# A change to a kernel

A Trainium2 kernel in raw Bass for eight cores. Each change is traced through the code before it is run; then its result is given, and at the end why.

## The inputs

From the reference program:

~~~python
kernel_name = 'mk_cond_resid_d2_seqx_r2_c8b920'
_drawn_inputs = setup_inputs
def setup_inputs(seed: int=0):
    np.random.seed(seed)
    _w = jnp.asarray
    def _rec_inputs():
        import jax
        import jax.numpy as jnp
        _rk = jax.random.key(seed)
        x = 7.22e-05 + 1 * jax.random.normal(jax.random.fold_in(_rk, 1), (8, 512, 1024), jnp.float32)
        _lenS = 512 - jax.random.randint(jax.random.fold_in(_rk, 7), (8,), 0, max(1, 512 // 4) + 1, jnp.int32)
        _lenS2 = 512 - jax.random.randint(jax.random.fold_in(_rk, 8), (8,), 0, max(1, 512 // 4) + 1, jnp.int32)
        cond_2048 = jax.random.bernoulli(jax.random.fold_in(_rk, 11), 0.5063, (8, 1024)).astype(jnp.float32)
        return (x, cond_2048)
    x, cond_2048 = _rec_inputs()
    def _L0_cond_setup():
        import jax, jax.numpy as jnp
        import numpy as np
        NH = 8
        NEG = -1e+30
        key = jax.random.key(seed)
        k1, k2, k3, k4 = jax.random.split(key, 4)
        B, D, T = (4, 512, 1024)
        x = jax.random.normal(k1, (B, D, T), dtype=jnp.float32)
        mask = jax.random.randint(k2, (B, T), 0, 2).astype(jnp.float32)
        lim = float(np.sqrt(6.0 / (D + D)))
        Wq = jax.random.uniform(k3, (D, D), dtype=jnp.float32, minval=-lim, maxval=lim)
        Wo = jax.random.uniform(k4, (D, D), dtype=jnp.float32, minval=-lim, maxval=lim)
        return {'x': x, 'mask': mask, 'Wq': Wq, 'Wo': Wo}
    _L0_cond_all = _L0_cond_setup()
    _L0_cond_in = {k: v for k, v in _L0_cond_all.items() if k in ('Wq', 'Wo')}
    del _L0_cond_all
    def _L1_cond_setup():
        import jax, jax.numpy as jnp
        import numpy as np
        key = jax.random.key(seed)
        k1, k2 = jax.random.split(key)
        B, T, C, K = (4, 2048, 1024, 4)
        x = jax.random.normal(k1, (B, T, C), dtype=jnp.float32)
        w = jax.random.normal(k2, (K, 1, C), dtype=jnp.float32) * 0.1
        return {'x': x, 'w': w}
    _L1_cond_all = _L1_cond_setup()
    _L1_cond_in = {k: v for k, v in _L1_cond_all.items() if k in ()}
    del _L1_cond_all
    return {'x': x, 'cond_2048': cond_2048, 'L0_cond_Wq': _L0_cond_in['Wq'], 'L0_cond_Wo': _L0_cond_in['Wo']}
def setup_inputs(seed=0):
    import zlib
    import numpy as np
    out = dict(_drawn_inputs(seed))
    spreads = {}
    factors = {}
    for name, (base, spread) in spreads.items():
        noise = np.random.default_rng([zlib.crc32(name.encode()), seed]).standard_normal(out[name].shape)
        drawn = base * np.exp(spread * noise) if base else spread * noise
        out[name] = jnp.asarray(drawn.astype(out[name].dtype))
    for name, factor in factors.items():
        out[name] = (out[name] * factor).astype(out[name].dtype)
    return out
~~~

## The kernel

This version passes the check below. Parts that the changes do not touch are left out, as marked.

~~~python
from contextlib import ExitStack
import concourse.bass as bass
from concourse import mybir
F32, F32R, F16, I32 = mybir.dt.float32, mybir.dt.float32r, mybir.dt.float16, mybir.dt.int32
ALU, ACT, AX = mybir.AluOpType, mybir.ActivationFunctionType, mybir.AxisListType
CORES, D, T, HEADS, TAPS = 8, 512, 1024, 8, 8
P = 128
DK = D // HEADS
DC = D // P
PAIRS = HEADS // 2
TT = T // P
SCALE = DK ** -0.5
NEG = -1e30
PAD = TAPS - 1
ROW = PAD + D + TAPS
BANK = 512
SHORT = 576
NT, UNITS = 5, 2 * PAIRS
WIDE, HALF = NT * P, SHORT // 2
BATCHES = (0, 1), (2, 3), (4,)
VALUE_TILES = (0, 1, 2), (3, 4)
PROBS = 6
X_PAIR, O_BANK, N_BANK = 4, 6, 7
PIECES = 4 * (((1, 1, 1), (1, 1, 1), (0, 0)),) + 2 * (((1, 0, 1), (1, 0, 1), (0, 0)),) + \
# ... lines 25 to 40 stand in the diff
MEAN_BANK = 6
LAG = 2
DEN_STEP = 2
SHIFT_SPOT = 1, 1
FULL_CONV_STEPS = (2,) * 8
PRODUCT_BUFFERS = 3
FULL_VECTOR_SPOTS = (PAIRS + 1, 0, 1), (PAIRS + 2, 0, 0), (PAIRS + 2, 4, 1)
S0, S1, X0, X1, O, N = SLOTS = range(6)
class Memory:
    pass
class Plan:
    def __init__(self, blocks):
        self.half, self.blocks = T // 2, blocks
        self.nt, self.wide = TT, T
        self.nq = max(b - a for a, b in blocks)
        self.units = [(qb, p) for qb in range(len(blocks)) for p in range(PAIRS)]
        self.n_p, self.n_s = 3, 2
        nt, units = self.nt, range(len(self.units))
        self.use, self.count, self.turn = {}, [0] * len(SLOTS), 0
        for i in range(nt):
            self._add(("T", i), (S0, S1, X0, X1)[i % 4])
        for key in self.opening():
            if key[0] == "M":
                self._add(key, (S0, S1)[self.pieces(key[1]).index(key[2]) % 2])
            elif key[0] != "MQ":
                self._add(key)
        self.beside = self._beside()
        self.steps = [(u, i) for u in units for i in range(nt)]
        for u in units:
            for i in range(nt):
                self._add(("S", u, i), (S0, S1)[(u * nt + i) % 2])
                for key in self.side(u, i):
                    self._add(key)
            self._add(("O", u), O)
        for n, j in enumerate(self.late_tiles()):
            self._add(("W", j), (S0, S1, X0)[n % 3])
        self._add(("DEN", units[-1]))
        self._add(("RB", units[-1]))
        self.conv_vector = self.early_tiles() + self.late_tiles()
        self.conv_ops = [(j, what) for j in self.conv_vector for what in ["add"] + list(range(TAPS))]
        self.conv_index = {op: n for n, op in enumerate(self.conv_ops)}
        self.conv_by, n = {}, 0
        for u in units:
            for i in range(nt):
                for key in self.side(u, i):
                    if key[0] == "W" and key[1] in self.conv_vector and key[3] == PAIRS:
                        n = max(n, self.conv_index[key[1], "add"] + 1)
                limit = min(m for m, (_, what) in enumerate(self.conv_ops) if what == "add" and m >= n)
                n = self.conv_by[u, i] = min(n + FULL_CONV_STEPS[u], limit)
        self.extras = list(range(nt))
    def _add(self, key, slot=None):
        if key[0] in ("DEN", "RB", "MB"):
            slot = N
        elif slot is None:
            slot = (X0, X1)[self.turn % 2]
            self.turn += 1
        if key[0] == "W":
            key = key[:2]
        self.use[key] = (slot, self.count[slot])
        self.count[slot] += 1
# ... lines 101 to 110 left out
    def opening(self):
        maxima, following = ([("M", u, piece) for piece in self.pieces(u)] for u in range(2))
        part = len(following) // 3
        n = len(maxima) // 2
        return ([("Q", 0, 0), ("Q", 0, 1)] + maxima[:2] + [("Q", 1, 0)] + maxima[2:n + 1]
                + maxima[n + 1:] + [("Q", 1, 1), ("V", 0, 0), ("V", 0, 1), ("SH", 0, 0), ("SH", 0, 1),
                                    ("Q", 2, 0)] + following[:part] + [("MQ",), ("V", 1, 0)]
                + following[part:2 * part] + [("MB",), ("Q", 2, 1), ("V", 1, 1)] + following[2 * part:])
    def _beside(self):
        nt, units = self.nt, range(len(self.units))
        beside = {(u, i, late): [] for u in units for i in range(nt) for late in range(2)}
        for u in units[1:]:
            beside[u, DEN_STEP, 1].append(("DEN", u - 1))
            beside[u, DEN_STEP + 1, 1].append(("RB", u - 1))
        for u in units[1:]:
            pieces, spots = self.pieces(u), self.maxima_spots(u)
            for n, piece in enumerate(pieces if u > 1 else []):
                beside[spots[n * len(spots) // len(pieces)]].append(("M", u, piece))
            for hh in range(2):
                beside[(u - 1, *SHIFT_SPOT)].append(("SH", u, hh))
        for a in range(2):
            for p in range(2, PAIRS):
                beside[p - 2, nt - 2 + a, 0].append(("V", p, a))
            beside[0, nt - 2 + a, 0].append(("Q", PAIRS - 1, a))
        for j, spot in zip(self.early_tiles(), FULL_VECTOR_SPOTS):
            beside[spot].append(("W", j, 0, PAIRS))
# ... lines 137 to 139 left out
        before = [(at - 1, nt - 1, 1)] if at > 0 else []
# ... lines 141 to 159 left out
    def summed(self, u, i):
# ... lines 161 to 167 left out
    def conv_end(self, j):
        return self.conv_index[j, TAPS - 1] + 1
# ... lines 170 to 180 left out
def gather(nc, pool, m, group):
    for j in range(*GROUPS[group]):
        nc.gpsimd.indirect_dma_start(m.xg[:, j, PAD:ROW], None, m.x_rows,
# ... lines 184 to 207 left out
def setup_pool(nc, pool, m):
# ... lines 209 to 218 left out
    nc.gpsimd.memset(m.ones[:], 1.0)
    nc.gpsimd.memset(m.xg[:, :, 0:PAD], 0.0).then_inc(m.shapes_ready, 1)
# ... lines 221 to 233 left out
def mean_values(nc, pe, m):
    pe.wait_ge(m.rows_summed, TT - 1)
    pe.wait_ge(m.shapes_ready, 3)
    for c in range(DC):
        last = nc.tensor.matmul(m.mean_sums[:, c:c + 1], m.mean_row[:, c * P:(c + 1) * P], m.ones[:, 0:1],
# ... lines 239 to 246 left out
def idle_products(nc, m, count):
    for n in range(count):
        nc.tensor.matmul(m.banks[O_BANK][:, :], m.ones_h[:], m.order_h[:, 0:BANK], start=True, stop=True)
def setup_tensor(nc, pe, m):
    pos = m.banks[7][:, 0:TT + 1]
# ... lines 252 to 255 left out
        last = nc.tensor.matmul(pos[:, j + 1:TT + 1], m.ones_h[:], m.mask_wide[:, j:j + 1].to_broadcast([P, TT - j]),
                                start=False, stop=True, skip_group_check=True)
    last.then_inc(m.counted, 1)
    pe.wait_ge(m.tokens_ready, 1)
    for group in range(len(GROUPS) - 1):
        if group > 1:
            pe.wait_ge(m.indices, group - 1)
        search(nc, pe, m, group, m.banks[FOUND_BANKS[group]])
# ... lines 264 to 273 left out
def setup_vector(nc, dve, m, r):
    pos = m.banks[7]
# ... lines 276 to 288 left out
    for hh in range(2):
        last = nc.vector.memset(f32(r.pick[hh * DK:hh * DK + 1, :]), 1.0)
# ... lines 291 to 312 left out
    take_indices(nc, dve, m, 0, m.banks[FOUND_BANKS[0]]).then_inc(m.indices, 1)
    for group in range(1, len(GROUPS) - 1):
        choose(nc, dve, m, group)
        take_indices(nc, dve, m, group, m.banks[FOUND_BANKS[group]]).then_inc(m.indices, 1)
def sum_rows(nc, pool, m, tiles):
    for j in tiles:
# ... lines 319 to 321 left out
        if j:
            total = m.xg[:, 0, PAD:PAD + D] if j == 1 else m.mean_row[:]
            nc.gpsimd.tensor_tensor(m.mean_row[:], total, m.xg[:, j, PAD:PAD + D], ALU.add).then_inc(m.rows_summed, 1)
def low_of_wo(nc, pool, m):
    pool.wait_ge(m.wo_high, 1)
    for c in range(DC):
        last = nc.gpsimd.tensor_tensor(m.wo_lo[:, c, :], m.wo_t[:, c, :], f32(m.wo_hi[:, c, :]), ALU.subtract)
# ... lines 329 to 334 left out
def path_memory(nc, plan):
    r = Memory()
    nq = plan.nq
    with ExitStack() as ctx:
# ... lines 339 to 341 left out
        r.q_parts = sb("q_parts", [P, PAIRS, 2, T], F32R)
        r.shift, r.ones_r = sb("shift", [P, 2, BANK], F32R), sb("ones_r", [P, P], F32R)
        r.v = sb("v", [P, PAIRS, T])
        r.prob = sb("prob", [P, plan.n_p, 2, nq])
        r.prob_sum = sb("prob_sum", [P, plan.n_s, 2, nq])
        r.recip = sb("recip", [P, TT])
        r.raw = sb("raw", [P, 2, nq])
# ... lines 349 to 351 left out
def tensor_program(nc, pe, m, r, plan):
    nt, half = plan.nt, plan.half
    last_unit = len(plan.units) - 1
    def claim(key):
        wait(pe, m.free[plan.slot(key)], plan.before(key))
        return m.psum[plan.slot(key)]
# ... lines 358 to 361 left out
    def transpose_rows(i):
        claim(("T", i))
# ... lines 364 to 366 left out
        for c in range(DC):
            last = nc.tensor.matmul(s[:, c * P:(c + 1) * P], m.xg[:, i, PAD + c * P:PAD + (c + 1) * P],
                                    m.diag[:, i, :], start=True, stop=True)
        filled(last, ("T", i))
    def project(p, a):
        q = claim(("Q", p, a))
# ... lines 373 to 386 left out
    def values(p, a):
        v = claim(("V", p, a))
        projected(p)
        for n, i in enumerate(plan.value_tiles(a)):
            for part in (1, 0):
                last = nc.tensor.matmul(v[:, n * P:(n + 1) * P], r.q_parts[:, p, part, i * P:(i + 1) * P],
                                        m.ident_r[:], start=part == 1, stop=part == 0)
        filled(last, ("V", p, a))
    def maxima(u, piece):
        p, (i, a, heads) = plan.units[u][1], piece
        s = claim(("M", u, piece))
        pe.wait_ge(m.q_high, 2 * (p + 1))
        for hh in heads:
            rows = slice(hh * DK, (hh + 1) * DK)
            high = r.q_parts[rows, p, 1, :]
# ... lines 402 to 404 left out
    def shift(u, hh):
        s = claim(("SH", u, hh))
# ... lines 407 to 413 left out
    def scores(u, i):
# ... lines 415 to 420 left out
        s = claim(("S", u, i))
        keys, queries = slice(i * P, (i + 1) * P), slice(q0, q1)
        for n in range(4):
            for hh in range(2):
                rows = slice(hh * DK, (hh + 1) * DK)
                low, high = r.q_parts[rows, p, 0, :], r.q_parts[rows, p, 1, :]
                w, x = ((high[:, keys], high[:, queries]), (low[:, keys], high[:, queries]),
                        (high[:, keys], low[:, queries]),
                        (r.ones_r[rows, :], r.shift[rows, u % 2, 0:q1 - q0]))[n]
                last = nc.tensor.matmul(s[:, hh, 0:q1 - q0], w, x, start=n == 0, stop=n == 3)
        filled(last, ("S", u, i))
    def context(u, i):
        qb, p = plan.units[u]
        nq = plan.blocks[qb][1] - plan.blocks[qb][0]
# ... lines 435 to 441 left out
        for hh in range(2):
            last = nc.tensor.matmul(m.psum[O][hh * DK:(hh + 1) * DK, 0:nq],
                                    r.v[:, p, i * P + hh * DK:i * P + (hh + 1) * DK],
                                    r.prob[:, (u * nt + i) % plan.n_p, hh, 0:nq], start=i == 0, stop=i == nt - 1)
        last.then_inc(m.contexts, 1)
    def denominators(u):
        s = claim(("DEN", u))
        pe.wait_ge(m.summed, plan.summed(u, nt - 1))
        n = len(plan.tiles(u))
        for t in range(2 * n):
            hh, i = divmod(t, n)
            last = nc.tensor.matmul(s[:, t:t + 1], r.prob_sum[:, u % plan.n_s, hh, i * P:(i + 1) * P],
                                    m.ones[:, 0:1], start=True, stop=True)
        filled(last, ("DEN", u))
    def spread(u):
        nq = plan.width(u)
        s = claim(("RB", u))
        pe.wait_ge(m.free[N], plan.after(("DEN", u)))
        n = len(plan.tiles(u))
        for i in range(n):
            cols = min(P, nq - i * P)
            for hh in range(2):
                last = nc.tensor.matmul(s[hh * DK:(hh + 1) * DK, i * P:i * P + cols],
                                        r.recip[:, hh * n + i:hh * n + i + 1].to_broadcast([P, DK]),
                                        m.ident[:, 0:cols], start=True, stop=True)
        filled(last, ("RB", u))
    def output_rows(j, pairs):
        if pairs[0] == 0:
            claim(("W", j))
        w = bank(("W", j))
        for c in pairs:
            for n, (ct, wo) in enumerate(((r.xt_hi, m.wo_hi), (r.xt_lo, m.wo_hi), (r.xt_hi, m.wo_lo))):
                last = nc.tensor.matmul(w, ct[:, c, j * P:(j + 1) * P], wo[:, c, :],
                                        start=c == 0 and n == 0, stop=c == PAIRS - 1 and n == 2)
        if pairs[-1] == PAIRS - 1:
            filled(last, ("W", j))
    def mean_row():
        s = claim(("MB",))
        pe.wait_ge(m.mean_taken, 1)
        pe.wait_ge(m.wo_high, 1)
        pe.wait_ge(m.wo_low, 1)
        for c in range(DC):
            for n, (mean, wo) in enumerate(((m.mean_hi, m.wo_hi), (m.mean_lo, m.wo_hi), (m.mean_hi, m.wo_lo))):
# ... lines 485 to 487 left out
    def work(key):
# ... lines 489 to 504 left out
        elif key[0] == "W":
            if key[1] == 0:
                pe.wait_ge(m.ctx_low, PAIRS)
                pe.wait_ge(m.wo_high, 1)
# ... lines 509 to 511 left out
    search(nc, pe, m, len(GROUPS) - 1, m.banks[FOUND_BANKS[-1]])
# ... lines 513 to 520 left out
    for u in range(len(plan.units)):
        for i in range(nt):
# ... lines 523 to 525 left out
            behind.append((u, i))
# ... lines 527 to 535 left out
    for n, j in enumerate(late):
        if n < 3:
            output_rows(j, range(PAIRS - 1))
# ... lines 539 to 541 left out
    for n, j in enumerate(late):
        output_rows(j, range(PAIRS - 1 if n < 3 else 0, PAIRS))
def scalar_program(nc, act, m, r, plan):
# ... lines 545 to 563 left out
    def shift(u, hh):
        s = ready(("SH", u, hh))
        row, n = hh * DK, len(plan.tiles(u)) * P
# ... lines 567 to 570 left out
    def probabilities(u, i):
        qb = plan.units[u][0]
        nq = plan.blocks[qb][1] - plan.blocks[qb][0]
        s = ready(("S", u, i))
        step = u * nt + i
        if step >= plan.n_p:
            act.wait_ge(m.contexts, step - plan.n_p + 1)
            act.wait_ge(m.summed, plan.summed(*divmod(step - plan.n_p, nt)))
        drained(nc.scalar.activation(r.prob[:, step % plan.n_p, :, 0:nq], s[:, :, 0:nq], ACT.Exp,
                                     bias=m.tail[:, i:i + 1], scale=SCALE), ("S", u, i))
    def raw_context(u):
        qb = plan.units[u][0]
        nq = plan.blocks[qb][1] - plan.blocks[qb][0]
        act.wait_ge(m.contexts, plan.contexts(u, nt - 1))
        wait(act, m.ctx_low, u - 1)
        nc.scalar.activation(r.raw[:, u % 2, 0:nq], m.psum[O][:, 0:nq], ACT.Copy).then_inc(m.free[O], 1)
# ... lines 587 to 623 left out
    nc.scalar.activation(m.wo_hi[:], m.wo_t[:], ACT.Copy).then_inc(m.wo_high, 1)
# ... lines 625 to 639 left out
def vector_program(nc, dve, m, r, plan):
# ... lines 641 to 685 left out
    def normalise(u):
        nq = plan.width(u)
        s = ready(("RB", u))
        dve.wait_ge(m.free[O], plan.after(("O", u)))
        raw = r.raw[:, u % 2, 0:nq]
        drained(nc.vector.tensor_tensor(raw, raw, s[:, 0:nq], ALU.mult), ("RB", u))
# ... lines 692 to 697 left out
    def add_attended(j):
        x, w = m.xg[:, j, PAD:PAD + D], first_bank(ready(("W", j)))
        dve.wait_ge(m.extra_added, j + 1)
        drained(nc.vector.scalar_tensor_tensor(x, w, m.valid[:, j:j + 1], x, ALU.mult, ALU.add), ("W", j))
    def conv_step(j, what):
        n = plan.conv_index[j, what]
        x, y = m.xg[:, j, PAD:PAD + D], m.y[:, j, :]
# ... lines 705 to 707 left out
        elif what == 0:
            dve.wait_ge(m.free[plan.slot(("W", j))], plan.after(("W", j)))
# ... lines 710 to 712 left out
        else:
            tap = what - 1
            ins = nc.vector.scalar_tensor_tensor(y, m.xg[:, j, tap:tap + D],
                                                 m.xg[:, j, PAD + D + tap:PAD + D + tap + 1], y,
# ... lines 717 to 721 left out
    def conv_to(count):
        for j, what in plan.conv_ops[next_conv[0]:count]:
            conv_step(j, what)
        next_conv[0] = max(next_conv[0], count)
    def work(key):
# ... lines 727 to 736 left out
        elif key[0] == "W" and key[3] == PAIRS:
            conv_to(plan.conv_index[key[1], "add"] + 1)
# ... lines 739 to 741 left out
    take_indices(nc, dve, m, len(GROUPS) - 1, m.banks[FOUND_BANKS[-1]]).then_inc(m.indices, 1)
# ... lines 743 to 752 left out
    for u in range(len(plan.units)):
        for i in range(nt):
# ... lines 755 to 758 left out
            conv_to(plan.conv_by[u, i])
# ... lines 760 to 762 left out
    conv_to(len(plan.conv_ops))
def gpsimd_program(nc, pool, m, r, plan):
# ... lines 765 to 772 left out
    def add_extra(i):
        pool.wait_ge(m.extra_made, i + 1)
        to = m.xg[:, i, PAD:PAD + D]
# ... lines 776 to 785 left out
    for u, (qb, _) in enumerate(plan.units):
        nq = plan.blocks[qb][1] - plan.blocks[qb][0]
        total = r.prob_sum[:, u % plan.n_s, :, 0:nq]
        for i in range(1, nt):
            step = u * nt + i
            if i == 1:
# ... lines 792 to 794 left out
                first = r.prob[:, (step - 1) % plan.n_p, :, 0:nq]
            else:
                pool.wait_ge(m.summed, plan.summed(u, i) - 1)
                first = total
            pool.wait_ge(m.free[plan.slot(("S", u, i))], plan.after(("S", u, i)))
            nc.gpsimd.tensor_tensor(total, first, r.prob[:, step % plan.n_p, :, 0:nq], ALU.add).then_inc(m.summed, 1)
# ... lines 801 to 806 left out
def tiles_of(u):
    return (0, 1, 2) if u < PAIRS else (3, 4)
def queries_of(u):
    return (0, 3 * P) if u < PAIRS else (3 * P, SHORT)
# ... lines 811 to 814 left out
class Order:
    def __init__(self):
        self.index, self.banks, self.prior = {}, {}, {}
# ... lines 818 to 821 left out
                   (("Q", 1, 1), 6), (("M", 0, 1, 1), X_PAIR), (("M", 0, 2, 1), 2),
                   (("V", 0, 0), 1), (("V", 0, 1), N_BANK), (("SH", 0), 0),
                   (("M", 1, 0, 0), X_PAIR), (("M", 1, 1, 0), 2)]
        side = {(0, 0): [(("Q", 2, 0), N_BANK), (("Q", 2, 1), 4)],
                (0, 1): [(("Q", 3, 0), N_BANK), (("Q", 3, 1), 4)],
                (0, 2): [(("F",), N_BANK)],
                (1, 0): [(("MEAN",), N_BANK), (("V", 1, 0), 4), (("V", 1, 1), 5)],
                (2, 0): [(("V", 2, 0), N_BANK), (("V", 2, 1), 4), (("MB",), 5)],
                (3, 0): [(("V", 3, 0), N_BANK), (("V", 3, 1), 4)],
                (5, 1): [(("W", 0), 4)],
# ... lines 832 to 839 stand in the diff
        for key, bank in opening:
            self._add(key, bank)
        pieces = [("M", u, i, a) for u in range(1, UNITS) for a in range(2) for i in tiles_of(u)]
        pieces = [key for key in pieces if key not in self.opening]
        self.side, self.pieces = {}, {}
        for u in range(UNITS):
            for b, steps in enumerate(BATCHES):
                self.pieces[u, b] = []
                for spot, count in enumerate(PIECES[u][b]):
                    self.pieces[u, b].append(pieces[:count])
                    pieces = pieces[count:]
                self.side[u, b] = [key for key, _ in side.get((u, b), [])]
                for spot, here in enumerate(self.pieces[u, b]):
                    for key in here:
                        self._add(key, X_PAIR)
                    if spot < len(steps):
                        self._add(("S", u, steps[spot]), 2 * ((u * NT + steps[spot]) % 2))
                for key, bank in side.get((u, b), []):
                    self._add(key, bank)
                for v, i in contexts_at(u, b):
                    if i == 0:
                        self._add(("O", v), O_BANK)
# ... lines 862 to 867 stand in the diff
            return
        banks = (bank, bank + 1) if key[0] in ("S", "M") else (bank,)
        self.index[key] = self.counts.get(key[0], 0)
        self.counts[key[0]] = self.index[key] + 1
        self.banks[key] = banks
        self.prior[key] = sorted({self.holder[n] for n in banks if n in self.holder})
        self.holder.update({n: key for n in banks})
    def done(self, key):
        return self.index[key] + 1
# ... lines 877 to 880 left out
    def closing(self, u, b):
        here = self.maxima(u, b)
        return [v for v in range(1, UNITS) if self.last_piece(v) in here]
def summed_to(u, i):
    return u * (NT - 1) + max(i, 1)
def short_memory(nc, m):
    r = Memory()
    with ExitStack() as ctx:
# ... lines 889 to 891 left out
        r.q_parts = sb("q_parts", [P, PAIRS, 2, WIDE], F32R)
        r.v = sb("v", [P, PAIRS, WIDE])
        r.prob = sb("prob", [P, PROBS, 2, 3 * P])
        r.prob_sum = sb("prob_sum", [P, 2, 2, 3 * P])
        r.raw = m.x_by_channel[:, DC - 1, 0:2 * 3 * P].rearrange("p (n q) -> p n q", n=2)
        r.product = m.x_by_channel[:, 0:2, :].rearrange("p c t -> p (c t)")[:, 0:PRODUCTS * D].rearrange(
            "p (n d) -> p n d", d=D)
# ... lines 899 to 903 left out
        r.tap_diag = [sb("tap_diag", [P, TAPS, P], F32R)]
    return r
def late_memory(nc, m, r):
    with ExitStack() as ctx:
        def sb(name, shape, dt=F32):
            return ctx.enter_context(nc.sbuf_tensor(f"{name}_late", shape, dt))
        r.rows_hi = [sb(f"rows_hi{n}", [P, PAD + D], F32R) for n in range(len(TENSOR_TILES))]
        r.rows_lo = [sb(f"rows_lo{n}", [P, PAD + D], F32R) for n in range(len(TENSOR_TILES))]
        r.tap_diag += [sb(f"tap_diag{n}", [P, TAPS, P], F32R) for n in range(1, len(TENSOR_TILES))]
def short_tensor(nc, pe, m, r, order):
    def claim(key):
        for k in order.prior[key]:
            pe.wait_ge(m.taken[k[0]], order.done(k))
        return m.banks[order.banks[key][0]]
    def claim_pair(key):
        claim(key)
        return m.pairs[order.banks[key][0] // 2]
    def taken(key):
        pe.wait_ge(m.taken[key[0]], order.done(key))
    def made(ins, key):
        ins.then_inc(m.made[key[0]], 1)
    def transpose_rows(i):
        s = claim(("T", i))
        pe.wait_ge(m.rows_in[i], 16)
        pe.wait_ge(m.diag_ready, i + 1)
        for c in range(DC):
            last = nc.tensor.matmul(s[:, c * P:(c + 1) * P], m.xg[:, i, PAD + c * P:PAD + (c + 1) * P],
                                    m.diag[:, i, :], start=True, stop=True)
        made(last, ("T", i))
    def project(p, a):
        q = claim(("Q", p, a))
        if p == 0:
            taken(("T", 2 if a == 0 else NT - 1))
            pe.wait_ge(m.indices, len(GROUPS) - 1)
        cols = slice(a * HALF, (a + 1) * HALF)
        for n, (w, xt) in enumerate(((m.wq_hi, r.xt_hi), (m.wq_hi, r.xt_lo), (m.wq_lo, r.xt_hi))):
# ... lines 940 to 944 left out
        made(last, ("Q", p, a))
    def values(p, a):
        v = claim(("V", p, a))
        taken(("Q", p, 1))
        pe.wait_ge(m.ident_ready, 1)
        for n, i in enumerate(VALUE_TILES[a]):
            for part in (1, 0):
                last = nc.tensor.matmul(v[:, n * P:(n + 1) * P], r.q_parts[:, p, part, i * P:(i + 1) * P],
                                        m.ident_r[:], start=part == 1, stop=part == 0)
        made(last, ("V", p, a))
    def maxima(u, i, a):
        p = u % PAIRS
        s = claim_pair(("M", u, i, a))
        pe.wait_ge(m.q_high, order.done(("Q", p, 0 if a == 0 and (i + 1) * P <= HALF else 1)))
        pe.wait_ge(m.blanked, 3)
        for hh in range(2):
            high = r.q_parts[hh * DK:(hh + 1) * DK, p, 1, :]
            last = nc.tensor.matmul(s[:, hh, 0:HALF], high[:, i * P:(i + 1) * P], high[:, a * HALF:(a + 1) * HALF],
                                    start=True, stop=True)
        made(last, ("M", u, i, a))
    def shift(u):
        s = claim(("SH", u))
# ... lines 967 to 971 left out
        made(last, ("SH", u))
    def scores(u, i):
        p, (q0, q1) = u % PAIRS, queries_of(u)
# ... lines 975 to 979 left out
        for n in range(4):
            for hh in range(2):
                rows = slice(hh * DK, (hh + 1) * DK)
                low, high = r.q_parts[rows, p, 0, :], r.q_parts[rows, p, 1, :]
                w, x = ((high[:, keys], high[:, queries]), (high[:, keys], low[:, queries]),
                        (low[:, keys], high[:, queries]), (r.pick[rows, :], r.shift[rows, u % 2, 0:q1 - q0]))[n]
                last = nc.tensor.matmul(s[:, hh, 0:q1 - q0], w, x, start=n == 0, stop=n == 3)
        made(last, ("S", u, i))
    def context(u, i):
        p, (q0, q1) = u % PAIRS, queries_of(u)
        if i == 0:
            claim(("O", u))
            if u < PAIRS:
                taken(("V", p, 1))
        taken(("S", u, i))
        for hh in range(2):
            last = nc.tensor.matmul(m.banks[O_BANK][hh * DK:(hh + 1) * DK, 0:q1 - q0],
                                    r.v[:, p, i * P + hh * DK:i * P + (hh + 1) * DK],
                                    r.prob[:, (u * NT + i) % PROBS, hh, 0:q1 - q0], start=i == 0, stop=i == NT - 1)
        last.then_inc(m.contexts, 1)
# ... lines 1000 to 1009 stand in the diff
            claim(("W", j))
            pe.wait_ge(m.wo_high, DC)
            pe.wait_ge(m.wo_low, DC)
        pe.wait_ge(m.ctx_low, PAIRS if j < 3 else PAIRS + pairs[-1] + 1)
        w = m.banks[order.banks["W", j][0]]
        for p in pairs:
            for n, (ct, wo) in enumerate(((r.xt_hi, m.wo_hi), (r.xt_lo, m.wo_hi), (r.xt_hi, m.wo_lo))):
                last = nc.tensor.matmul(w, ct[:, p, j * P:(j + 1) * P], wo[:, p, :],
# ... lines 1018 to 1034 stand in the diff
        for c in range(DC):
            last = nc.tensor.matmul(s, r.xbar[:, c:c + 1].to_broadcast([P, P]), m.wq_t[:, c, :],
                                    start=c == 0, stop=c == DC - 1)
        made(last, ("MEAN",))
    def mean_row():
        s = claim(("MB",))
        pe.wait_ge(m.taken["MEAN"], 1)
        for c in range(DC):
            last = nc.tensor.matmul(s[:, c * P:(c + 1) * P], r.attended_mean[:, c:c + 1].to_broadcast([P, P]),
                                    m.ident[:], start=True, stop=True)
        made(last, ("MB",))
    def work(key):
# ... lines 1047 to 1060 left out
        elif key[0] == "W":
            output_rows(key[1], range(PAIRS) if key[1] < 3 else range(2))
        elif key[0] == "C":
            convolve(key[1])
        elif key[0] == "F":
            search(nc, pe, m, len(GROUPS) - 1, claim(key))
    idle_products(nc, m, WARM[-1])
    for key in order.opening:
        work(key)
    for u in range(UNITS):
        for b, steps in enumerate(BATCHES):
            for spot, here in enumerate(order.pieces[u, b]):
                for key in here:
                    work(key)
                if spot < len(steps):
                    scores(u, steps[spot])
            for key in order.side[u, b]:
                work(key)
            for step in contexts_at(u, b):
                context(*step)
            if b == 1 and u:
                denominators(u - 1)
    for i in BATCHES[-1]:
        context(UNITS - 1, i)
# ... lines 1085 to 1092 stand in the diff
    def made(key):
        act.wait_ge(m.made[key[0]], order.done(key))
        return m.banks[order.banks[key][0]]
    def taken(ins, key):
        ins.then_inc(m.taken[key[0]], 1)
    def high_of_rows(i):
        s = made(("T", i))
        nc.scalar.activation(r.xt_hi[:, :, i * P:(i + 1) * P], s.rearrange("p (c n) -> p c n", c=DC),
                             ACT.Copy).then_inc(m.t_high, 1)
    def high_of_projection(p, a):
        s = made(("Q", p, a))
        nc.scalar.activation(r.q_parts[:, p, 1, a * HALF:(a + 1) * HALF], s[:, 0:HALF],
                             ACT.Copy).then_inc(m.q_high, 1)
    def copy_values(p, a):
        s, tiles = made(("V", p, a)), VALUE_TILES[a]
        taken(nc.scalar.activation(r.v[:, p, tiles[0] * P:(tiles[-1] + 1) * P], s[:, 0:len(tiles) * P], ACT.Copy),
              ("V", p, a))
    def shift(u):
        s, n = made(("SH", u)), len(tiles_of(u)) * P
        if u > 1:
            act.wait_ge(m.made["S"], order.done(("S", u - 2, NT - 1)))
        taken(nc.scalar.activation(r.shift[:, u % 2, 0:n], s[:, 0:n], ACT.Copy), ("SH", u))
    def probabilities(u, i):
        nq, step = queries_of(u)[1] - queries_of(u)[0], u * NT + i
        act.wait_ge(m.made["S"], order.done(("S", u, i)))
        s = m.pairs[order.banks["S", u, i][0] // 2]
        if step >= PROBS:
            act.wait_ge(m.contexts, step - PROBS + 1)
            act.wait_ge(m.summed, summed_to(*divmod(step - PROBS, NT)))
        taken(nc.scalar.activation(r.prob[:, step % PROBS, :, 0:nq], s[:, :, 0:nq], ACT.Exp,
                                   bias=m.tail[:, i:i + 1], scale=SCALE), ("S", u, i))
    def raw_context(u):
        nq = queries_of(u)[1] - queries_of(u)[0]
        act.wait_ge(m.contexts, (u + 1) * NT)
        wait(act, m.ctx_low, u - 1)
        taken(nc.scalar.activation(r.raw[:, u % 2, 0:nq], m.banks[O_BANK][:, 0:nq], ACT.Copy), ("O", u))
    def high_of_context(u):
        q0, q1 = queries_of(u)
        act.wait_ge(m.normalised, u + 1)
        nc.scalar.activation(r.xt_hi[:, u % PAIRS, q0:q1], m.banks[N_BANK][:, 0:q1 - q0],
# ... lines 1133 to 1138 left out
    def high_of_wo(c):
        act.wait_ge(m.wo_in, 16)
        nc.scalar.activation(m.wo_hi[:, c, :], m.wo_t[:, c, :], ACT.Copy).then_inc(m.wo_high, 1)
    def mean_row():
        s = made(("MB",))
        taken(nc.scalar.activation(m.mean_row[:], s, ACT.Copy), ("MB",))
    def spread_tap(turn, tap):
        j = TENSOR_TILES[turn]
        act.wait_ge(m.taps_ready, 1)
        factor = m.xg[:, j, PAD + D + tap:PAD + D + tap + 1] if tap < PAD else m.last_tap[:, j:j + 1]
        nc.scalar.activation(r.tap_diag[turn][:, tap, :], m.ident[:], ACT.Copy,
                             scale=factor).then_inc(m.taps_spread, 1)
    def high_of_attended(j):
        act.wait_ge(m.taken["W"], order.done(("W", j)))
        nc.scalar.activation(r.rows_hi[TENSOR_TILES.index(j)][:], m.xg[:, j, 0:PAD + D],
                             ACT.Copy).then_inc(m.rows_high, 1)
    def product(n):
        j, tap = MADE[n]
        if n == 0:
            act.wait_ge(m.taps_ready, 1)
        if n >= PRODUCTS:
            act.wait_ge(m.extra_added, EXTRAS.index(MADE[n - PRODUCTS]) + 1)
        rows, factor = ((m.mean_row[:], m.invalid[:, j:j + 1]) if tap is None else
                        (m.xg[:, j, tap:tap + D], m.xg[:, j, PAD + D + tap:PAD + D + tap + 1]))
        nc.scalar.activation(r.product[:, n % PRODUCTS, :], rows, ACT.Copy, scale=factor).then_inc(m.extra_made, 1)
    def last_product(j):
        act.wait_ge(m.extra_added, EXTRAS.index((j, None)) + 1)
        nc.scalar.activation(m.y[:, j, :], m.xg[:, j, PAD:PAD + D], ACT.Copy,
# ... lines 1167 to 1173 left out
    def copy_convolved(j):
        s = made(("C", j))
        taken(nc.scalar.activation(m.y[:, j, :], s, ACT.Copy), ("C", j))
    def work(key):
# ... lines 1178 to 1187 left out
        elif key[0] == "C":
            copy_convolved(key[1])
    for i in range(NT):
        high_of_rows(i)
    for key in order.opening:
        work(key)
    for u in range(UNITS):
        for b, steps in enumerate(BATCHES):
            for i in steps:
                probabilities(u, i)
            for key in order.side[u, b]:
                work(key)
            if b == 0 and u:
                raw_context(u - 1)
            if b == 2 and u:
                high_of_context(u - 1)
# ... lines 1204 to 1210 stand in the diff
                    for tap in range(TAPS * b // 3, TAPS * (b + 1) // 3):
                        spread_tap(turn, tap)
# ... lines 1213 to 1218 stand in the diff
    def made(key):
        dve.wait_ge(m.made[key[0]], order.done(key))
        return m.banks[order.banks[key][0]]
    def taken(ins, key):
        ins.then_inc(m.taken[key[0]], 1)
    def low_of_rows(i):
        s = made(("T", i))
        dve.wait_ge(m.t_high, i + 1)
        cols = slice(i * P, (i + 1) * P)
        taken(nc.vector.tensor_tensor(r.xt_lo[:, :, cols], s.rearrange("p (c n) -> p c n", c=DC),
                                      f32(r.xt_hi[:, :, cols]), ALU.subtract), ("T", i))
    def low_of_projection(p, a):
        s = made(("Q", p, a))
        dve.wait_ge(m.q_high, order.done(("Q", p, a)))
        low, high = (r.q_parts[:, p, n, a * HALF:(a + 1) * HALF] for n in range(2))
        taken(nc.vector.tensor_tensor(low, s[:, 0:HALF], f32(high), ALU.subtract), ("Q", p, a))
    def mean_through_wo(chunks):
        values = made(("MEAN",))
# ... lines 1237 to 1243 left out
    def maxima(u, i, a):
        made(("M", u, i, a))
        s = m.pairs[order.banks["M", u, i, a][0] // 2]
        taken(nc.vector.tensor_reduce(r.neg_max[:, u % 2, a, :, i - tiles_of(u)[0]], s[:, :, 0:HALF], AX.X,
                                      ALU.max, negate=True), ("M", u, i, a))
    def combine(u):
        n = len(tiles_of(u))
        dve.wait_ge(m.taken["M"], order.done(order.last_piece(u)))
        if u > 1:
            dve.wait_ge(m.made["SH"], order.done(("SH", u - 2)))
# ... lines 1254 to 1258 left out
    def normalise(u):
        nq = queries_of(u)[1] - queries_of(u)[0]
        s = made(("DEN", u))
        rows = s[:, 0:nq]
        nc.vector.reciprocal(rows, rows).then_inc(m.inverted, 1)
        dve.wait_ge(m.taken["O"], order.done(("O", u)))
        dve.wait_ge(m.inverted, u + 1)
        nc.vector.tensor_tensor(rows, r.raw[:, u % 2, 0:nq], rows, ALU.mult).then_inc(m.normalised, 1)
    def low_of_context(u):
        q0, q1 = queries_of(u)
        dve.wait_ge(m.ctx_high, u + 1)
        nc.vector.tensor_tensor(r.xt_lo[:, u % PAIRS, q0:q1], m.banks[N_BANK][:, 0:q1 - q0],
                                f32(r.xt_hi[:, u % PAIRS, q0:q1]), ALU.subtract).then_inc(m.ctx_low, 1)
    def add_attended(j):
        x, w = m.xg[:, j, PAD:PAD + D], made(("W", j))
        dve.wait_ge(m.extra_added, EXTRAS.index((j, None)) + 1)
        taken(nc.vector.scalar_tensor_tensor(x, w, m.valid[:, j:j + 1], x, ALU.mult, ALU.add), ("W", j))
    def low_of_attended(j):
        turn = TENSOR_TILES.index(j)
        dve.wait_ge(m.taken["W"], order.done(("W", j)))
        dve.wait_ge(m.rows_high, turn + 1)
        nc.vector.tensor_tensor(r.rows_lo[turn][:], m.xg[:, j, 0:PAD + D], f32(r.rows_hi[turn][:]),
                                ALU.subtract).then_inc(m.rows_low, 1)
    def conv_step(j, tap):
        x, y = m.xg[:, j, PAD:PAD + D], m.y[:, j, :]
        if tap == PAD:
            if j < NT:
                dve.wait_ge(m.taken["W"], order.done(("W", j)))
            else:
                dve.wait_ge(m.extra_added, EXTRAS.index((j, None)) + 1)
# ... lines 1289 to 1291 left out
        else:
            dve.wait_ge(m.conv, CONV_STEPS.index((j, tap - 1 if tap else PAD)) + 1)
            ins = nc.vector.scalar_tensor_tensor(y, m.xg[:, j, tap:tap + D],
                                                 m.xg[:, j, PAD + D + tap:PAD + D + tap + 1], y,
                                                 ALU.mult, ALU.add)
        ins.then_inc(m.conv, 1)
    def conv_to(count):
        for step in CONV_STEPS[next_step[0]:count]:
            conv_step(*step)
        next_step[0] = max(next_step[0], count)
    def work(key):
# ... lines 1303 to 1306 left out
        elif key[0] == "F":
            taken(take_indices(nc, dve, m, len(GROUPS) - 1, m.banks[N_BANK]), key)
        elif key[0] == "W" and key[1] < 3:
# ... lines 1310 to 1313 left out
    for i in range(NT):
        low_of_rows(i)
    for key in order.opening:
        work(key)
        if key == order.last_piece(0):
            combine(0)
    for u in range(UNITS):
        for b, steps in enumerate(BATCHES):
            for n, key in enumerate(order.maxima(u, b)):
                work(key)
                if n == 0 and b == 0 and 1 < u <= PAIRS + 1:
                    low_of_context(u - 2)
            for v in order.closing(u, b):
# ... lines 1327 to 1329 left out
            if (u, b) == (1, 1):
                for j in range(TT):
                    dve.wait_ge(m.rows_in[j], 16)
                dve.wait_ge(m.shapes_ready, 3)
                nc.vector.tensor_scalar(m.last_tap[:], m.xg[:, :, ROW - 1], 1.0, None,
                                        ALU.add).then_inc(m.taps_ready, 1)
                dve.wait_ge(m.taps_ready, 1)
            for key in order.side[u, b]:
                work(key)
            if (u, b) == (0, 1):
# ... lines 1340 to 1348 stand in the diff
    add_attended(3)
    low_of_attended(LAST_TENSOR)
    conv_to(len(CONV_STEPS))
def short_gpsimd(nc, pool, m, r, order):
    def scatter(j):
        nc.gpsimd.indirect_dma_start(m.out, bass.IndirectOffsetOnAxis(ap=m.token_at[:, j:j + 1], axis=0),
                                     m.y[:, j, :], None).then_inc(m.stored, 16)
    def store(j):
        if j in TENSOR_TILES:
            pool.wait_ge(m.taken["C"], order.done(("C", j)))
        elif j in POOL_TILES:
            pool.wait_ge(m.extra_added, EXTRAS.index((j, PAD - 1)) + 1)
        else:
# ... lines 1362 to 1368 stand in the diff
        j, tap = EXTRAS[n]
        x, y = m.xg[:, j, PAD:PAD + D], m.y[:, j, :]
        if n == 0:
            pool.wait_ge(m.taken["MB"], 1)
        if tap == 0:
            pool.wait_ge(m.last_products, POOL_TILES.index(j) + 1)
        if tap:
            pool.wait_ge(m.extra_added, n)
        if (j, tap) in MADE:
            made = MADE.index((j, tap))
            pool.wait_ge(m.extra_made, made + 1)
            more = r.product[:, made % PRODUCTS, :]
        else:
            more = m.mean_row[:]
        to = x if tap is None else y
        ins = nc.gpsimd.tensor_tensor(to, to, more, ALU.add)
        ins.then_inc(m.extra_added, 1)
    done = 0
# ... lines 1387 to 1393 stand in the diff
                if u > 1:
                    pool.wait_ge(m.made["DEN"], order.done(("DEN", u - 2)))
                first = r.prob[:, (step - 1) % PROBS, :, 0:nq]
            else:
                pool.wait_ge(m.summed, summed_to(u, i) - 1)
                first = total
            nc.gpsimd.tensor_tensor(total, first, r.prob[:, step % PROBS, :, 0:nq], ALU.add).then_inc(m.summed, 1)
        if u == 0:
# ... lines 1402 to 1408 stand in the diff
        for j in STORES[u]:
            store(j)
    for j in STORES[UNITS]:
        store(j)
    pool.wait_ge(m.stored, 16 * TT)
def cond_attn_conv(nc, x_rows, x, maskT, wqT, woT, wo, out):
    with ExitStack() as ctx:
        def sb(name, shape, dt=F32):
            return ctx.enter_context(nc.sbuf_tensor(name, shape, dt))
# ... lines 1418 to 1423 left out
        weights = sb("weights_then_rows", [P, 2 * DC * D])
        m.wq_t, m.wo_t = (w.rearrange("p (c n) -> p c n", c=DC) for w in (weights[:, 0:DC * D], weights[:, DC * D:]))
        m.y = weights[:].rearrange("p (j d) -> p j d", j=TT)
        m.wq_hi, m.wq_lo = sb("wq_hi", [P, DC, D], F32R), sb("wq_lo", [P, DC, D], F32R)
        m.wo_hi, m.wo_lo = sb("wo_hi", [P, DC, D], F32R), sb("wo_lo", [P, DC, D], F32R)
        m.xg = sb("xg", [P, TT, ROW])
        m.ident, m.ident_r = sb("ident", [P, P]), sb("ident_r", [P, P], F32R)
        m.ones, m.ones_h = sb("ones", [P, P]), sb("ones_h", [P, P], F16)
# ... lines 1432 to 1439 left out
        m.x_by_channel, m.wo_by_row = sb("x_by_channel", [P, DC, T]), sb("wo_by_row", [P, DC, D])
        m.xbar, m.mean_row = sb("xbar", [P, DC]), sb("mean_row", [P, D])
# ... lines 1442 to 1445 left out
        m.banks = [s[:, a, :] for s in two for a in range(2)] + [s[:, :] for s in one]
        m.psum = m.pairs[0:2] + m.banks[X_PAIR:]
        m.mean_column, m.mean_sums = (m.banks[MEAN_BANK][:, n * DC:(n + 1) * DC] for n in range(2))
        m.iotas, m.blank, m.shapes_ready = sem("iotas"), sem("blank"), sem("shapes_ready")
        m.mask_in, m.mask_ready, m.wq_in = sem("mask_in"), sem("mask_ready"), sem("wq_in")
        m.wo_in, m.counted, m.mirrored = sem("wo_in"), sem("counted"), sem("mirrored")
# ... lines 1452 to 1455 left out
        m.wq_high, m.wq_low, m.wo_high = sem("wq_high"), sem("wq_low"), sem("wo_high")
# ... lines 1457 to 1459 left out
        m.contexts, m.summed, m.conv = sem("contexts"), sem("summed"), sem("conv")
# ... lines 1461 to 1463 left out
        m.extra_made, m.extra_added, m.last_products = sem("extra_made"), sem("extra_added"), sem("last_products")
        m.normalised = sem("normalised")
        m.taps_spread, m.rows_high, m.blanked = sem("taps_spread"), sem("rows_high"), sem("blanked")
        m.made = {kind: sem(f"made_{kind}") for kind in KINDS}
        m.taken = {kind: sem(f"taken_{kind}") for kind in KINDS[:-1]}
        m.taken["DEN"], m.inverted = m.ctx_low, sem("inverted")
        m.rows_low, m.wo_rows_in = sem("rows_low"), sem("wo_rows_in")
# ... lines 1471 to 1478 left out
            m.before = early_sb("before", [P, P], F16)
# ... lines 1480 to 1510 left out
def kernel(x, cond_2048, L0_cond_Wq, L0_cond_Wo):
# ... lines 1512 to 1521 left out
    out = nc.dram_tensor("out", [T, D], F32, kind="ExternalOutput").ap()
# ... lines 1523 to 1525 left out
~~~

## The check

Each version is built for the chip and then run in the instruction-level simulator with its race detector on. The run must end, and the outputs must be finite and agree with the reference within bounds. A version can fail by a data race, a semaphore race, a deadlock, NaN or inf, wrong values, a read of memory that it has not written, or a refusal by the build. The simulator fills memory that was never written with NaN and refuses most reads of bytes that still belong to an earlier tile. The race detector takes semaphore waits and drains, with what follows from them, as order. Queue order serves between TensorE's matmuls and transposes, except in the row-tile case below; on another engine it does not order a compute instruction's write after an earlier compute instruction's read, whatever the distance. It also counts as data races, when nothing orders them, two engines on one PSUM bank and 32-partition quadrant, reads included; two matmuls from different row tiles of one tiling mode into one bank and quadrant; and two Pool instructions in which different Q7 cores both read or both write the same 16 partitions, the cores being counted from each operand's start partition. A wait on an engine's compute instruction covers its earlier compute instructions. Most reads of SBUF or PSUM bytes last written under another tensor's name are refused, padding included.

## Change 1, to the kernel above

~~~diff
--- before.py
+++ after.py
@@ -25,16 +25,17 @@
     2 * (((0, 0, 0), (0, 0, 0), (0, 0)),)
 KINDS = "T", "Q", "M", "V", "SH", "S", "O", "W", "C", "F", "MEAN", "MB", "DEN"
 TENSOR_TILES, POOL_TILES, LAST_TENSOR = (0, 2, 4), (7,), 4
-SPREAD_AT = PAIRS - 1, PAIRS, PAIRS + 1
+SPREAD_AT = PAIRS - 1, PAIRS + 1, PAIRS + 2
 TAP_ORDER = (PAD,) + tuple(range(PAD))
 CONV_STEPS = [(j, tap) for tap in TAP_ORDER for j in (5, 6)] + [(j, tap) for j in (1, 3) for tap in TAP_ORDER]
 CONV_BY = 5 * ((0, 0, 0),) + ((2, 5, 8), (11, 14, 17), (20, 22, 24))
-EXTRAS = [(j, None) for j in (5, 6, 0, 1, 2, 3, 4, 7)] + [(7, tap) for tap in range(PAD)]
-EXTRAS_BY = 0, 0, 0, 2, 5, 8, 12, 15
+EXTRAS = [(5, None), (6, None), (7, None), (0, None), (7, 0), (7, 1), (7, 2), (1, None), (7, 3), (7, 4), (2, None),
+          (7, 5), (7, 6), (3, None), (4, None)]
+EXTRAS_BY = 0, 0, 3, 6, 9, 12, 15, 15
 MADE = [(j, tap) for j, tap in EXTRAS if j < NT or tap is not None]
 PRODUCTS = 3
-MADE_BY = (0, 0, 0), (0, 0, 0), (0, 0, 0), (0, 0, 1), (2, 3, 3), (4, 5, 5), (6, 8, 9), (10, 11, 12)
-STORES = (), (), (), (), (), (), (0,), (5, 6), (1, 7, 2, 4, 3)
+MADE_BY = (0, 0, 0), (0, 0, 0), (0, 1, 1), (1, 2, 3), (4, 5, 6), (7, 8, 9), (10, 11, 12), (12, 12, 12)
+STORES = (), (), (), (), (), (), (7, 0), (5, 6), (1, 2, 4, 3)
 GROUPS = (0, 1), (1, 3), (3, 5), (5, TT)
 FOUND_BANKS = 3, 1, 3, 1
 WARM = 2, 2, 3, 2
@@ -832,8 +833,7 @@
                 (5, 2): [(("W", 1), 5), (("A", 0), None)],
                 (6, 0): [(("W", 2), 4)],
                 (6, 1): [(("C", 0), 5), (("A", 2), None)],
-                (7, 0): [(("C", 2), 5)],
-                (7, 1): [(("W", 3), 4), (("W", 4), 5)]}
+                (7, 1): [(("W", 4), 4), (("W", 3), 5)]}
         for u in range(UNITS - 1):
             side[u, 2] = [(("SH", u + 1), 2 * ((u * NT + NT) % 2))] + side.get((u, 2), [])
         self.opening = [key for key, _ in opening]
@@ -862,6 +862,7 @@
                 if b == 1 and u:
                     self._add(("DEN", u - 1), N_BANK)
         self._add(("DEN", UNITS - 1), N_BANK)
+        self._add(("C", 2), 1)
         self._add(("C", LAST_TENSOR), 0)
     def _add(self, key, bank):
         if bank is None:
@@ -1000,10 +1001,16 @@
     def denominators(u):
         nq = queries_of(u)[1] - queries_of(u)[0]
         s = claim(("DEN", u))
-        pe.wait_ge(m.summed, summed_to(u, NT - 1))
-        for hh in range(2):
-            last = nc.tensor.matmul(s[hh * DK:(hh + 1) * DK, 0:nq], m.ones[:, 0:DK],
-                                    r.prob_sum[:, u % 2, hh, 0:nq], start=True, stop=True)
+        terms = [r.prob_sum[:, u % 2]]
+        if u == UNITS - 1:
+            pe.wait_ge(m.summed, summed_to(u, NT - 2))
+            terms.append(r.prob[:, (u * NT + NT - 1) % PROBS])
+        else:
+            pe.wait_ge(m.summed, summed_to(u, NT - 1))
+        for n, term in enumerate(terms):
+            for hh in range(2):
+                last = nc.tensor.matmul(s[hh * DK:(hh + 1) * DK, 0:nq], m.ones[:, 0:DK], term[:, hh, 0:nq],
+                                        start=n == 0, stop=n == len(terms) - 1)
         made(last, ("DEN", u))
     def output_rows(j, pairs):
         if pairs[0] == 0:
@@ -1018,17 +1025,25 @@
                                         start=p == 0 and n == 0, stop=p == PAIRS - 1 and n == 2)
         if pairs[-1] == PAIRS - 1:
             made(last, ("W", j))
+    def convolve_part(j, part):
+        turn = TENSOR_TILES.index(j)
+        if part:
+            pe.wait_ge(m.rows_low, turn + 1)
+            rows = r.rows_lo[turn]
+        else:
+            claim(("C", j))
+            pe.wait_ge(m.taps_spread, (turn + 1) * TAPS)
+            pe.wait_ge(m.rows_high, turn + 1)
+            rows = r.rows_hi[turn]
+        y = m.banks[order.banks["C", j][0]]
+        for tap in range(TAPS):
+            last = nc.tensor.matmul(y, r.tap_diag[turn][:, tap, :], rows[:, tap:tap + D],
+                                    start=part == 0 and tap == 0, stop=part == 1 and tap == TAPS - 1)
+        if part:
+            made(last, ("C", j))
     def convolve(j):
-        y, turn = claim(("C", j)), TENSOR_TILES.index(j)
-        pe.wait_ge(m.taps_spread, (turn + 1) * TAPS)
-        pe.wait_ge(m.rows_high, turn + 1)
-        for part, rows in enumerate((r.rows_hi[turn], r.rows_lo[turn])):
-            if part:
-                pe.wait_ge(m.rows_low, turn + 1)
-            for tap in range(TAPS):
-                last = nc.tensor.matmul(y, r.tap_diag[turn][:, tap, :], rows[:, tap:tap + D],
-                                        start=part == 0 and tap == 0, stop=part == 1 and tap == TAPS - 1)
-        made(last, ("C", j))
+        convolve_part(j, 0)
+        convolve_part(j, 1)
     def mean_values():
         s = claim(("MEAN",))
         pe.wait_ge(m.channel_mean, DC)
@@ -1085,8 +1100,10 @@
     denominators(UNITS - 1)
     output_rows(4, [2])
     output_rows(3, [2])
+    convolve_part(2, 0)
     output_rows(4, [3])
     output_rows(3, [3])
+    convolve_part(2, 1)
     convolve(LAST_TENSOR)
 def short_scalar(nc, act, m, r, order):
     next_product = [0]
@@ -1204,7 +1221,7 @@
             if u == 0 and b < 2:
                 channel_means(b)
             if u < DC and b == 2:
-                high_of_wo(u)
+                high_of_wo(DC - 1 - u)
             products_to(MADE_BY[u][b])
             for turn, at in enumerate(SPREAD_AT):
                 if u == at:
@@ -1213,6 +1230,7 @@
     raw_context(UNITS - 1)
     high_of_context(UNITS - 1)
     high_of_attended(LAST_TENSOR)
+    copy_convolved(2)
     copy_convolved(LAST_TENSOR)
 def short_vector(nc, dve, m, r, order):
     next_step = [0]
@@ -1340,9 +1358,9 @@
                 choose(nc, dve, m, len(GROUPS) - 1)
             if b == 2 and u > PAIRS:
                 low_of_context(u - 1)
-            conv_to(CONV_BY[u][b])
             if b == 1 and u:
                 normalise(u - 1)
+            conv_to(CONV_BY[u][b])
     normalise(UNITS - 1)
     low_of_context(UNITS - 1)
     add_attended(4)
@@ -1362,7 +1380,7 @@
             pool.wait_ge(m.conv, CONV_STEPS.index((j, PAD - 1)) + 1)
         scatter(j)
     def low_of_wo_chunk(c):
-        pool.wait_ge(m.wo_high, c + 1)
+        pool.wait_ge(m.wo_high, DC - c)
         nc.gpsimd.tensor_tensor(m.wo_lo[:, c, :], m.wo_t[:, c, :], f32(m.wo_hi[:, c, :]),
                                 ALU.subtract).then_inc(m.wo_low, 1)
     def extra(n):
@@ -1387,7 +1405,7 @@
     for u in range(UNITS):
         nq = queries_of(u)[1] - queries_of(u)[0]
         total = r.prob_sum[:, u % 2, :, 0:nq]
-        for i in range(1, NT):
+        for i in range(1, NT if u < UNITS - 1 else NT - 1):
             step = u * NT + i
             pool.wait_ge(m.taken["S"], step + 1)
             if i == 1:
@@ -1402,7 +1420,7 @@
             pool.wait_ge(m.taken["F"], 1)
             gather(nc, pool, m, len(GROUPS) - 1)
         if u < DC:
-            low_of_wo_chunk(u)
+            low_of_wo_chunk(DC - 1 - u)
         for n in range(done, EXTRAS_BY[u]):
             extra(n)
         done = EXTRAS_BY[u]
~~~

### Trace

Step 1. Inventory, in diff order.
- `SPREAD_AT` becomes 3, 5, 6 (`tap_diag`, `taps_spread`).
- `EXTRAS`, `EXTRAS_BY`, `MADE_BY` are reordered and start earlier (`xg`, `y[7]`, `product`, `extra_added`, `extra_made`).
- `STORES` moves tile 7 to unit 6.
- `side` drops C2 at (7, 0) and swaps W4 to bank 4, W3 to bank 5; C2 is added last, in bank 1.
- `denominators` of unit 7 takes step 39 straight from `prob`.
- `convolve` is split; C2's halves go between W products.
- ACT and Pool walk the Wo chunks 3, 2, 1, 0; ACT copies C2 at the end.
- DVE runs `conv_to` after `normalise`; Pool's unit 7 loop ends at i = 3.

Step 2. `SPREAD_AT`. Turn 0 fills at u = 3, turn 1 at u = 5, turn 2 at u = 6, eight increments each, all on ACT. C0 needs 8 at (6, 1); C2 needs 16 and C4 24, both after unit 7. `tap_diag[1:]` lies in late memory, whose aliasing is left out, but those writes only move later.

Step 3. Are the lists consistent? `MADE` drops (5, 6, 7; None), leaving (0,N),(7,0),(7,1),(7,2),(1,N),(7,3),(7,4),(2,N),(7,5),(7,6),(3,N),(4,N): 12, equal to `MADE_BY`'s last count. `EXTRAS` has 15. The stores are 7, 0, 5, 6, 1, 2, 4, 3, eight in all, for `16 * TT`.

Step 4. Can the product ring deadlock? Pool u = 2 does extras 0-2 with no product, only `taken["MB"]`, which ACT gives at (2, 0). Pool u = 3 needs p0-p2, made at (2, 1), (3, 1), (3, 2). p3 at (4, 0) waits `extra_added` 4, p4 5, p5 6, all Pool u = 3. p6-p8 at u = 5 wait 7, 8, 9, from Pool u = 4, which needs p3-p5. p9-p11 at u = 6 wait 10, 11, 12, from Pool u = 5. Each wait looks back a unit. ACT's probabilities look six steps back: step 31 wants `summed_to(5, 0)` = 21, behind Pool's u = 4 extras, whose p5 came at (4, 2). No cycle.

Step 5. `y` overlays the weights: y[4 + c] is `wo_t` chunk c. Does the early write of y[7] hit chunk 3 while it is read? `last_product(7)` waits `extra_added` index 2 + 1 = 3. Pool's extra 2 follows its own `low_of_wo_chunk(3)` at u = 0, which waited `wo_high >= 1`, and ACT's first chunk is now 3. A wait on an engine's compute instruction covers its earlier compute instructions, so both reads are finished. The reversal exists for this.

The counts match: c = 3, 2, 1, 0 wait 1, 2, 3, 4. y[5] and y[6] are chunks 1 and 2, lowered at Pool u = 2 and 1 before extra 0. PE waits for all DC chunks.

Step 6. Does product 1, (7, 0), read `xg[:, 7]` before (7, None) is added? With n = 1 it has no ring wait. The `products_to` body is left out, but in the passing code product 5 was also (7, 0), with a ring wait of only 5 where (7, None) needed 8. So `last_product`, which does wait for it, must already come first there. If its call follows the tap, the new wait is 3, met at Pool u = 2, before ACT reaches (3, 1).

Step 7. Product 0 reads `mean_row`, written by ACT itself at (2, 0). The Trainium skill's VectorE page says that a same-engine read after write can be stale without a semaphore, and reports the same for a ScalarE accumulator, so queue order cannot close this. Now at (2, 1): side (2, 0) puts MB in bank 5; `PIECES[2][1]` starts with one M, which claims banks 4 and 5, so PE waits `taken["MB"]`. Then S(2, 2) is issued, and ACT waits `made["S"]` for it before `products_to`. That closes it.

Its output lies over `x_by_channel`: `channel_means` ended before `pe.wait_ge(m.channel_mean, DC)` or its equivalent in MEAN, which precedes MB, on the same chain.

Step 8. Extra 0 now adds to `xg[:, 5]` at u = 2. Has the gather landed, and does Pool know? DVE waits every `rows_in` at (1, 1). At (2, 0) the second M claims the pair from the first, whose DVE take comes after that wait; S(2, 1) follows it, ACT takes it, and Pool waits `taken["S"]` for step 11 before its extras. Ordered.

Step 9. Other `extra_added` readers. `add_attended` 0, 1, 2 wait 4, 8, 11 at (5, 1), (5, 2), (6, 0): Pool u = 3, 4, 5. Tiles 3 and 4 wait 14 and 15, Pool u = 6. `store(7)` waits 13, already counted at u = 6. Conv of 5 and 6 waits 1 and 2. Within y[7], tap n waits `extra_added >= n`, so the interleaving leaves each add after the preceding one.

Step 10. The W swap. Indices become W4 = 3, W3 = 4. PE finishes W4 before W3, and DVE adds 4 before 3, so `taken["W"]` is 4 after tile 4. ACT's `high_of_attended(4)` and `low_of_attended` wait 4, right; conv of 3 waits 5. Claims: W4 waits W2's take (bank 4), W3 waits C0's (bank 5). `ctx_low` 6 is reached at (6, 2).

Step 11. C2 in bank 1. The last holder is S(7, 3), step 38, banks 0 and 1; `claim` waits its take. SH(7) went to bank 2. C indices 0, 1, 2 match the order C0, C2, C4 on PE and ACT. Its open group is alone in bank 1 while W4 and W3 run in 4 and 5; C4 goes to bank 0, apart from ACT's read of bank 1. `rows_high` 2 and `rows_low` 2 come at (6, 1). ACT blocks on tile 4's take before copying C2, but no PE instruction waits for that copy, so no cycle.

Step 12. `denominators(7)`. Pool increments three times for unit 7: 28 + 3 = 31 = `summed_to(7, 3)`. The extra term is prob slot 39 % 6 = 3, and `context(7, 4)` just before waited `taken(("S", 7, 4))`. Nobody overwrites slot 3 after. Flags: hh = 0 and 1 write partitions 0-63 and 64-127, so each start clears only its own quadrants; the PSUM page calls groups in different quadrants independent. Both terms, `term[:, hh, 0:nq]`, are fp32 in SBUF, shape [128, 192]. No later wait asks for `summed` 32.

Step 13. `conv_to` after `normalise`: both stay on DVE and touch different buffers; `normalise` waits only on DEN and O, which need no conv. No order is lost.

Step 14. Weighing. No fault stands. The riskiest access is `last_product` writing y[7] over `wo_t` chunk 3 from unit 3; `act.wait_ge(m.extra_added, EXTRAS.index((j, None)) + 1)` with the reversed Wo chunks closes it. The remaining doubt lies in the omitted `products_to` body. The forecast is a pass.

Verdict before the run: it passes the check (chance of passing: 88 in 100).

### Result

The version passed the check. It also gave the right result on a Trainium2 chip.

## Why change 1 passed

A near version failed with a data race:

~~~text
RaceCondition: Single-core race (core 0)
READ(weights_then_rows) without proper synchronization with prior op WRITE(weights_then_rows) which is Activation instruction #71, but this READ is only synchronized with Activation instructions through #70.
Prior Instruction I-3351 : ACT Activation wait:S[extra_added]>=3 out=[dt.float32@weights_then_rows_set+3584:[[4096, 128], [1, 512]]] in=[dt.float32@xg_set+3696:[[4216, 128], [1, 512]], 0, dt.float32@last_tap_set+7:[[8, 128], [1, 1]], 0] func=ActivationFunctionType.Copy  update:S[last_products]++1
[cut]
~~~

From that version to this one:

~~~diff
--- before.py
+++ after.py
@@ -1222,5 +1222,5 @@
                 channel_means(b)
             if u < DC and b == 2:
-                high_of_wo(u)
+                high_of_wo(DC - 1 - u)
             products_to(MADE_BY[u][b])
             for turn, at in enumerate(SPREAD_AT):
@@ -1381,5 +1381,5 @@
         scatter(j)
     def low_of_wo_chunk(c):
-        pool.wait_ge(m.wo_high, c + 1)
+        pool.wait_ge(m.wo_high, DC - c)
         nc.gpsimd.tensor_tensor(m.wo_lo[:, c, :], m.wo_t[:, c, :], f32(m.wo_hi[:, c, :]),
                                 ALU.subtract).then_inc(m.wo_low, 1)
@@ -1421,5 +1421,5 @@
             gather(nc, pool, m, len(GROUPS) - 1)
         if u < DC:
-            low_of_wo_chunk(u)
+            low_of_wo_chunk(DC - 1 - u)
         for n in range(done, EXTRAS_BY[u]):
             extra(n)
~~~

The easiest break is the early write of `m.y[:, 7, :]`. `m.y` overlays the weights, and y[7] starts at 7 × 512 = 3584, which is also the start of `wo_t` chunk 3 (2048 + 3 × 512). The new `EXTRAS` puts (7, None) at index 2, so `last_product(7)` waits only for `extra_added` 3, reached in Pool's unit 2.

With `low_of_wo_chunk(DC - 1 - u)` Pool lowers chunk 3 in unit 0, after `pool.wait_ge(m.wo_high, DC - c)`, here 1, which `high_of_wo(DC - 1 - u)` meets with chunk 3 first. Both reads therefore lie behind the third `extra_added`. The rule is the check's: a wait on an engine's compute instruction covers its earlier compute instructions.

The near version kept `high_of_wo(u)` and `low_of_wo_chunk(u)`, so chunk 3 was read in unit 3, after that count. Its message names the write: `wait:S[extra_added]>=3`, out at +3584, `update:S[last_products]++1`. The part printed does not name the reader. Likely it is ACT's own `high_of_wo(3)`, since Pool's read waits for that instruction.

In the kernel before the change, ascending order was safe because (7, None) was index 7, so the write waited for 8, reached in Pool's unit 5.

The trace in hindsight. The forecast was right. Step 5 decided it, with the buffer and the count that the near version's message confirms, and the reversal that the diff between the two versions isolates.

Step 1, "C2 is added last": `("C", LAST_TENSOR)` is added after it. In the same step, "C2's halves go between W products" holds for the first half only: `convolve_part(2, 1)` follows the last W product, `output_rows(3, [3])`. Step 6, "before ACT reaches (3, 1)": nothing orders that. ACT's steps 17 and 18 wait for `summed` 9 and 10, both before Pool's unit 2 extras. Step 9, "tap n waits `extra_added >= n`": n in that wait is the index in `EXTRAS`, not the tap, so tap 1 waits for 5, and tap 0 waits for `last_products` instead. Step 13, "waits only on DEN and O": `normalise` also has `dve.wait_ge(m.inverted, u + 1)`.

Step 6 also leaned on the left-out `products_to` body. The pass settles, for the simulator, that product 1 is ordered after the (7, None) add; the call order stays unprinted.

To carry over. When a change makes a write into an overlaid buffer earlier, list every read of the bytes underneath and check that the lowered wait count still lies behind each of them.
